# A change to a kernel

A Trainium2 kernel in raw Bass. Each change is traced through the code before it is run; then its result is given, and at the end why.

## The inputs

From the reference program:

~~~python
kernel_name = 'mk_prb_d1_jaxref_r4_9ba0bd'
~~~

The reference program's inputs, by name, type and shape:

~~~text
L0_attn_hidden_states: float32 [1, 2048, 512]
L0_attn_Wq: float32 [512, 384]
L0_attn_Wk: float32 [512, 384]
L0_attn_Wv: float32 [512, 768]
L0_attn_Wa: float32 [512, 6]
L0_attn_Wb: float32 [512, 6]
L0_attn_Wg: float32 [512, 768]
L0_attn_Wo: float32 [768, 512]
L0_attn_conv_wq: float32 [384, 4]
L0_attn_conv_wk: float32 [384, 4]
L0_attn_conv_wv: float32 [768, 4]
L0_attn_A_log: float32 [6]
L0_attn_dt_bias: float32 [6]
L0_attn_norm_weight: float32 [128]
L0_ffn_gate_cp: float32 [8134]
L0_ffn_up_cp: float32 [8134]
L0_ffn_down_cp: float32 [8134]
~~~

## The kernel

This version passes the check below. Parts that the changes do not touch are left out, as marked.

~~~python
import concourse.bass as bass
from concourse import mybir
from contextlib import ExitStack
import numpy as np
F32 = mybir.dt.float32
F16 = mybir.dt.float16
BF16 = mybir.dt.bfloat16
U8 = mybir.dt.uint8
ALU = mybir.AluOpType
ACT = mybir.ActivationFunctionType
T_ALL, D = 2048, 512
HB = D // 128
ST = 512
NST = T_ALL // ST
CH = 128
NCH = ST // CH
NH, DK, DV = 6, 64, 128
NPAIR = NH // 2
KD, VD = NH * DK, NH * DV
TAPS = 4
NQK = 2 * KD // 128
NV = VD // 128
NBLK = NQK + NV
WCOLS = 2 * KD + 2 * VD
EPS = 1e-5
INTER = 2048
IB = INTER // 128
SUB = 32
NSUB = CH // SUB
W_SCALE = 64.0
NCP = max(16, int(INTER * D / 128.9))
NCOL = INTER * D // 128
NCR = NCOL // 128
MID = 64
NW = 8
# ... lines 36 to 42 stand in the diff
KQ_HEADS = ((0, 2), (1, 3), (4,), (5,))
def spline_shapes():
    n = NCOL * 128
    t = np.linspace(0.0, NCP - 1.0, n, dtype=np.float64)
    i = np.clip(np.floor(t).astype(np.int64), 0, NCP - 2)
    first = i.reshape(NCOL, 128)[:, 0]
    knot = (i.reshape(NCOL, 128) == first[:, None]).sum(axis=1)
    step = (NCP - 1.0) / (n - 1)
    start = t.reshape(NCOL, 128)[:, 0] - first
    frac = (start + MID * step).astype(np.float32).reshape(128, NCR)
    powers = np.stack([((np.arange(128) - MID) * step) ** k for k in range(4)])
    hi = powers.astype(np.float16)
    lo = (powers - hi).astype(np.float16)
    shift = np.arange(NCOL) - first
    cuts = [0] + [int(c) for c in np.nonzero(np.diff(shift))[0] + 1] + [NCOL]
    runs = [(a, b, int(first[a])) for a, b in zip(cuts[:-1], cuts[1:])]
# ... lines 59 to 62 left out
def group_shapes(knot, start, powers, step):
# ... lines 64 to 84 left out
    hi = basis.astype(np.float16)
    own = kn[member].transpose(1, 0, 2).reshape(128, NG, 1)
    before = (own > sample.reshape(1, NG, NW)).reshape(128, NG * NW)
# ... lines 88 to 91 left out
class At:
    def __init__(self, reg, off):
        self.reg, self.off = reg, off
    def val(self, per, n):
        assert self.first() or self.off * per + n > 0
        return self.off * per + n if self.reg is None else self.reg * per + (self.off * per + n)
    def idx(self):
        return self.off if self.reg is None else self.reg + self.off
    def first(self):
        return self.reg is None and self.off == 0
class Steps:
    def __init__(self, per):
        self.per, self.n = per, 0
    def start(self, at):
        assert self.n in (0, self.per), (self.n, self.per)
        self.at, self.n = at, 0
# ... lines 108 to 110 left out
def bank_uses():
# ... lines 112 to 141 left out
            order += [(6, ("QS", c, 0)), (7, ("QS", c, 1)), (4, ("dS", c)), (5, ("AU", c, 0)), (6, ("AU", c, 1))]
    per, table = [0] * 8, {}
    for bank, u in order:
# ... lines 145 to 172 stand in the diff
        self.pieces = [(A.Wk, 0, 0), (A.Wq, 0, KD)]
        self.pieces += [(A.Wg, 384 * i, 2 * KD + VD + 384 * i) for i in range(2)]
        self.pieces += [(A.Wv, 384 * i, 2 * KD + 384 * i) for i in range(2)]
    def parts(self, i):
        P = self.P
        if i < len(self.pieces):
            col = self.pieces[i][2]
            return (self.stage[i % NSTG].rearrange("p (b n) -> p b n", b=HB),
# ... lines 181 to 187 left out
    def load_piece(self, eng, i):
        if i >= NSTG:
            eng.wait_ge(self.lo_done, self.count(i - NSTG))
        if i < len(self.pieces):
            w, c0, _ = self.pieces[i]
# ... lines 193 to 197 left out
    def load_decay_weights(self, sp):
        sp.dma_start(self.ab_stage[:, :, 0:NH], self.A.Wa.rearrange("(b p) n -> p b n", p=128)).then_inc(self.ab_in, 16)
        sp.dma_start(self.ab_stage[:, :, NH:2 * NH], self.A.Wb.rearrange("(b p) n -> p b n", p=128)).then_inc(self.ab_in, 16)
    def load_small(self, sp):
        A, P, small_in = self.A, self.P, self.small_in
        sp.dma_start(P.dtb[:], A.dt_bias.partition_broadcast(128)).then_inc(small_in, 16)
        sp.dma_start(P.nega[:], A.A_log.partition_broadcast(128)).then_inc(small_in, 16)
# ... lines 205 to 207 left out
        sp.dma_start(P.taps[:, NQK:NBLK, :], A.cwv.rearrange("(b p) t -> p b t", p=128)).then_inc(small_in, 16)
        sp.dma_start(self.nw[:], A.nw.rearrange("(p a) -> p a", a=1)).then_inc(small_in, 16)
        sp.dma_start(self.frac[:, 0, :], A.frac).then_inc(small_in, 16)
    SMALL = 16 * (2 + 2 * NPAIR + 3)
    def pad_control_points(self, sp):
        A, scr, padded = self.A, self.scr, self.padded
        for m, cp in enumerate((A.gate_cp, A.up_cp, A.down_cp)):
            row = cp.rearrange("(a n) -> a n", a=1)
            sp.dma_start(scr.pad[m:m + 1, 1:1 + NCP], row).then_inc(padded, 16)
            sp.dma_start(scr.pad[m:m + 1, 0:1], row[:, 0:1]).then_inc(padded, 16)
            for e in range(2):
                sp.dma_start(scr.pad[m:m + 1, 1 + NCP + e:2 + NCP + e], row[:, NCP - 1:NCP]).then_inc(padded, 16)
    def gather_control_points(self, sp):
        scr, runs = self.scr, self.A.runs
        sp.wait_ge(self.padded, 12 * 16)
        for c0, c1, j0 in runs:
            src = bass.AP(tensor=scr.pad.tensor, offset=scr.pad.offset + j0,
# ... lines 225 to 240 stand in the diff
    def piece_high(self, act, i):
        act.wait_ge(self.staged[i % NSTG], 16 * (i // NSTG + 1))
        src, hi, _ = self.parts(i)
        if i == len(self.pieces):
            act.wait_ge(self.small_in, self.SMALL)
            self.nc.scalar.activation(self.nw_s[:], self.nw[:], ACT.Copy, scale=W_SCALE).then_inc(self.nw_ready, 1)
            act.wait_ge(self.nw_ready, 1)
        scale = W_SCALE if i < len(self.pieces) else self.nw_s[:]
        self.nc.scalar.activation(hi, src, ACT.Copy, scale=scale).then_inc(self.hi_done, 1)
    def decay_rates(self, act):
        P = self.P
# ... lines 252 to 255 left out
    def decay_weights_low(self, dve):
        dve.wait_ge(self.hi_done, 3)
        self.nc.vector.scalar_tensor_tensor(out=self.P.wab_lo[:], in0=self.ab_stage[:], scalar=W_SCALE, in1=self.P.wab_hi[:],
                                            op0=ALU.mult, op1=ALU.subtract).then_inc(self.lo_done, 1)
    def piece_low(self, dve, i):
        dve.wait_ge(self.hi_done, self.count(i))
        src, hi, lo = self.parts(i)
        scale = W_SCALE if i < len(self.pieces) else self.nw_s[:]
# ... lines 264 to 307 stand in the diff
        def made(ins):
            n[0] += 1
# ... lines 310 to 330 left out
def attend(nc, A, scr, P, nst=NST):
    uses, per = bank_uses()
    with ExitStack() as ctx:
        def sb(name, shape, dt=F32):
            return ctx.enter_context(nc.sbuf_tensor(name, shape, dt))
        def sem(name):
            return ctx.enter_context(nc.semaphore(name))
# ... lines 338 to 341 left out
        raw = sb("raw", [128, 3, ST + TAPS - 1])
        cv = sb("cv", [128, 2, ST])
# ... lines 344 to 359 left out
        inv = sb("inv", [128, 3, SUB * SUB])
# ... lines 361 to 393 left out
        dve_step, t32_step = sem("dve_step"), sem("t32_step")
        halo_used, raw_ready, cv_ready, silu_done, sq_ready = (
            sem("halo_used"), sem("raw_ready"), sem("cv_ready"), sem("silu_done"), sem("sq_ready"))
# ... lines 397 to 399 left out
        diag_ready, t_placed, w_placed = sem("diag_ready"), sem("t_placed"), sem("w_placed")
# ... lines 401 to 404 left out
        prep = Preparation(nc, A, scr, P, sb, sem,
                           [BA[:, 0, NCHH // 2 * i:NCHH // 2 * (i + 1), :].rearrange("p i c -> p (i c)") for i in range(2)]
                           + [V[:, NCH // 2 * i:NCH // 2 * (i + 1), :, :].rearrange("p c h d -> p (c h d)") for i in range(2)],
                           inv[:].rearrange("p i c -> p (i c)"), W[:].rearrange("p i c -> p (i c)"), T1)
        late_full, late_done = sem("late_full"), sem("late_done")
        ODD = (slice(SUB, 2 * SUB), slice(3 * SUB, 4 * SUB))
        EVEN = (slice(0, SUB), slice(2 * SUB, 3 * SUB))
        TOP, BOTTOM = slice(0, 64), slice(64, 128)
# ... lines 413 to 419 stand in the diff
        x_v = A.x.rearrange("(s t p) d -> s p t d", t=NCH, p=128)
        y_v = scr.y.rearrange("(s t p) d -> s t p d", t=NCH, p=128)
        xr_v = A.x.rearrange("(s t p) d -> s t p d", t=NCH, p=128)
# ... lines 423 to 433 left out
        def _(pe):
# ... lines 435 to 445 left out
            def ln_transposes(s, tiles):
                if not s.first():
                    pe.wait_ge(downs.picked, NCH * (s.idx() - 1) + (2 if tiles[0] == 0 else 3))
# ... lines 449 to 508 left out
            def chunk_scores(s, c):
                if c == 0:
                    pe.wait_ge(silu_done, s.val(NBLK, NQK))
                for p, heads in enumerate(KQ_HEADS):
                    ps, f = claim(("KQ", c, p), s)
                    for k, h in enumerate(heads):
                        rows = slice(DK * (h % 2), DK * (h % 2) + DK)
# ... lines 516 to 524 left out
            def solve(s):
                pe.wait_ge(t32_step, s.val(T32_STEPS, T32_STEPS - 1))
                for k in range(NCH + 3):
# ... lines 528 to 554 left out
                    c, c2 = k - 2, k - 3
# ... lines 556 to 579 left out
            def state_products(s, c, name, which):
                out = [claim((name, c, hf), s) for hf in range(2)]
                for h in range(NH):
                    rows = slice(DK * (h % 2), DK * (h % 2) + DK)
# ... lines 584 to 717 left out
        def _(dve):
# ... lines 719 to 750 left out
            def link(ins):
                n = steps.next()
                ins.then_inc(dve_step, 1)
                dve.wait_ge(dve_step, n)
# ... lines 755 to 827 left out
            def invert_blocks(s):
                t32.start(s)
                def step(ins):
# ... lines 831 to 846 left out
                for j in range(SUB - 1):
                    n = SUB - 1 - j
                    todo = []
                    for k in range(2):
                        c0, c1 = half * k, min(half * (k + 1), j + 1)
# ... lines 852 to 975 left out
            def recur(b, c, following=None):
# ... lines 977 to 990 left out
                downs.pick(dve, NCH * b.idx() + c, SCRATCH)
                state(b, c)
                if following is not None and c == 0:
                    ln_moments(following)
# ... lines 995 to 1000 stand in the diff
                residual(b, NCH - 2)
                og_part(b, NCH - 1)
# ... lines 1003 to 1013 left out
            dve.wait_ge(prep.small_in, prep.SMALL)
            dve.wait_ge(prep.nega_ready, 2)
            dve.wait_ge(prep.const_made, CONSTANTS)
# ... lines 1017 to 1042 left out
        def _(act):
            sc = nc.scalar
            def xn_high(s, tiles):
                if not s.first() and tiles[0] == 0:
                    act.wait_ge(spilled, s.val(32, 0))
                for t in tiles:
                    filled(act, ("ln", t), s)
                    ps, _ = out_of(("ln", t))
# ... lines 1051 to 1058 left out
            def gates(s, c, h):
# ... lines 1060 to 1063 left out
                ps, d = out_of(u)
                sc.activation(gate[:, c, 384 * h:384 * h + 384], ps[:, 0:384], ACT.Silu, scale=1.0 / W_SCALE).then_inc(d, 1)
            def raw_out(s, n):
# ... lines 1067 to 1072 stand in the diff
                    act.wait_ge(raw_ready, s.val(NBLK, n - 2))
                    if 3 <= n < NQK + 3:
                        act.wait_ge(cv_ready, s.val(NQK, n - 2))
                    else:
                        act.wait_ge(v_conv, s.val(NV, (n - 2 if n < 3 else n - NQK - 2)))
                sc.activation(raw[:, n % 3, TAPS - 1:], ps[:], ACT.Copy, scale=1.0 / W_SCALE).then_inc(d, 1)
            def v_taps(s, n):
                i = n - NQK
                ready(act, ("blk", n), s)
                act.wait_ge(silu_done, s.val(NBLK, n - 1))
# ... lines 1083 to 1091 left out
                act.wait_ge(raw_ready, s.val(NBLK, n + 1))
# ... lines 1093 to 1116 left out
            def decay_exps(s):
# ... lines 1118 to 1121 left out
                for r in range(2):
                    rows = slice(DK * r, DK * r + DK)
# ... lines 1124 to 1132 left out
            def take_diagonals(s, c):
# ... lines 1134 to 1138 left out
                for q in range(NSUB):
                    rows = slice(SUB * q, SUB * q + SUB)
                    ins = sc.activation(diag[rows, NH * c:NH * c + NH, :], BA[rows, 0, NH * c:NH * c + NH, rows], ACT.Copy)
                ins.then_inc(diag_ready, 1)
            def place_inverses(s):
                act.wait_ge(t32_step, s.val(T32_STEPS, T32_STEPS - 1))
                for q in range(2):
                    rows = slice(SUB * q, SUB * q + SUB)
# ... lines 1147 to 1219 left out
            def og_high(s, c):
                for hf in range(2):
                    u = ("OT", c, hf)
                    filled(act, u, s)
                    ps, _ = out_of(u)
# ... lines 1225 to 1267 left out
        def _(pool):
# ... lines 1269 to 1272 left out
            def spill(s):
# ... lines 1274 to 1276 left out
                pool.dma_start(scr.xl[s.idx()], x_lo[:].rearrange("p b c -> p (b c)")).then_inc(spilled, 16)
# ... lines 1278 to 1280 left out
            def halo(s, n):
                ready(pool, ("blk", n), s)
                g_.tensor_tensor(out=raw[:, n % 3, 0:TAPS - 1], in0=P.halo[:, n, :], in1=P.zeros[:], op=ALU.add).then_inc(halo_used, 1)
                pool.wait_ge(halo_used, s.val(NBLK, n + 1))
                g_.tensor_tensor(out=P.halo[:, n, :], in0=raw[:, n % 3, ST:ST + TAPS - 1], in1=P.zeros[:], op=ALU.add).then_inc(raw_ready, 1)
            def add_taps(s, n):
# ... lines 1287 to 1289 left out
                g_.tensor_tensor(out=c, in0=c, in1=tp[:, 0, :], op=ALU.add).then_inc(tap_step, 1)
# ... lines 1291 to 1293 left out
                g_.tensor_tensor(out=tp[:, 1, :], in0=tp[:, 1, :], in1=tp[:, 2, :], op=ALU.add).then_inc(tap_step, 1)
                pool.wait_ge(tap_step, s.val(2 * NV, 2 * i + 2))
                g_.tensor_tensor(out=c, in0=c, in1=tp[:, 1, :], op=ALU.add).then_inc(v_conv, 1)
            def square(s, n):
                pool.wait_ge(silu_done, s.val(NBLK, n + 1))
                src = kq[:, n % NPAIR, n // NPAIR, :]
                g_.tensor_tensor(out=square_of(n), in0=src, in1=src, op=ALU.mult).then_inc(sq_ready, 1)
            def masked_g(s, c):
                if c >= 2:
                    filled(pool, ("D", c - 2, 1), s)
                elif not s.first():
                    pool.wait_ge(downs.picked, NCH * s.idx())
                g_.tensor_tensor(out=gm[c % 2], in0=P.upto[:].unsqueeze(1).broadcast_to([128, NH, CH]),
                                 in1=g[:, c, :].unsqueeze(2).broadcast_to([128, NH, CH]), op=ALU.mult).then_inc(gm_ready, 1)
            def mask_weights(s, c):
                ready(pool, ("KQ", c, len(KQ_HEADS) - 1), s)
                a = BA[:, 1, NH * c:NH * c + NH, :]
                g_.tensor_tensor(out=a, in0=a, in1=P.upto[:].unsqueeze(1).broadcast_to([128, NH, CH]),
                                 op=ALU.mult).then_inc(a_masked, 1)
            def local(s):
                for n in range(NQK):
                    halo(s, n)
                    if n == 4:
                        pool.wait_ge(g_ready, s.val(1, 1))
# ... lines 1318 to 1327 stand in the diff
                                 op=ALU.pow).then_inc(nk_ready, 1)
                for c in range(NCH - 1):
                    mask_weights(s, c)
                halo(s, NQK)
                for n in range(NQK, NBLK):
                    add_taps(s, n)
                    if s.first() and n == NBLK - 3:
                        pool.wait_ge(prep.coef_out, prep.COEF_OUT)
                        g_.memset(W[:], 0.0).then_inc(prep.cleared, 1)
                mask_weights(s, NCH - 1)
                if s.first():
                    pool.wait_ge(prep.cleared, 1)
                pool.wait_ge(a_masked, s.val(NCH, NCH))
                pool.wait_ge(t32_step, s.val(T32_STEPS, T32_STEPS))
                for n, q in enumerate((2, 3, 0, 1)):
# ... lines 1343 to 1355 stand in the diff
            prep.constants(pool)
            g_.memset(diag[:], 0.0).then_inc(prep.diag_cleared, 1)
# ... lines 1358 to 1360 left out
            for r in range(nst - 1):
                s, b = At(None, r + 1), At(None, r)
                beside(b, 0)
                ln_scale(s)
                norm_scale(b, 0)
# ... lines 1366 to 1376 stand in the diff
                beside(b, c)
                norm_scale(b, c)
            pool.wait_ge(og_ready, b.val(NCH, NCH))
            downs.low(pool, NCH * b.idx() + NCH - 1)
        @block.sync
        def _(sp):
# ... lines 1383 to 1406 left out
            prep.store_coefficients(sp)
            downs.load_powers(sp)
            samples.load_constants(sp)
            for r in range(nst - 1):
                s, b = At(None, r + 1), At(None, r)
                load_x(s, b)
# ... lines 1413 to 1434 stand in the diff
            sp.wait_ge(v_conv, b.val(NV, NV))
            sp.wait_ge(t32_step, b.val(T32_STEPS, 3))
            for c in range(2):
                downs.load(sp, NCH * b.idx() + c)
            for c in range(2, NCH):
                downs.load(sp, NCH * b.idx() + c)
# ... lines 1441 to 1448 left out
            sp.wait_ge(samples.kept, 32)
            sp.wait_ge(downs.down_stored, 32 * nst)
# ... lines 1451 to 1455 left out
def feed(nc, A, scr, nst=NST):
    with ExitStack() as ctx:
        def sb(name, shape, dt=F32):
            return ctx.enter_context(nc.sbuf_tensor(name, shape, dt))
        def sem(name):
            return ctx.enter_context(nc.semaphore(name))
# ... lines 1462 to 1470 left out
        dw = sb("dw", [128, IB, 2, D], F16)
# ... lines 1472 to 1476 left out
        it = sb("it", [128, 2, IB, ST], F16)
        its = (it[:], dn[:].rearrange("p i a d -> p (i a d)").rearrange("p (a i c) -> p a i c", a=2, i=IB))
# ... lines 1479 to 1482 left out
        member = sb("member", [128, IB], mybir.dt.uint32)
        ident = sb("fident", [128, 128])
# ... lines 1485 to 1491 stand in the diff
        moved = [sem(f"moved{n}") for n in range(MOVES)]
        gate_made, up_made, sg_ready, h_ready, hi_ready, it_ready = (
# ... lines 1494 to 1496 left out
        y_v = scr.y.rearrange("(s t p) d -> s t p d", t=NCH, p=128)
        o_v = A.out.rearrange("(n p) d -> n p d", p=128)
# ... lines 1499 to 1507 left out
        def _(sp):
            def load_x(s):
                if not s.first():
                    sp.wait_ge(feat_made, s.val(NP, 0))
                sp.dma_start(x_hi[:].rearrange("p b c -> p (b c)"), scr.xh[s.idx()]).then_inc(x_in, 16)
                sp.dma_start(x_lo[:].rearrange("p b c -> p (b c)"), scr.xl[s.idx()]).then_inc(x_in, 16)
            def move(s, n):
                g, b = n // HB, n % HB
                sp.wait_ge(feat_lo, s.val(NP, n + 1))
                for part, half in ((f_hi, 0), (f_lo, 64)):
                    sp.dma_start(f[half + NF * b:half + NF * (b + 1), s.idx() % 2, 8 * g:8 * g + 8, :],
                                 part[:, n % MOVES, :]).then_inc(moved[n % MOVES], 16)
# ... lines 1520 to 1523 left out
            for m in range(2):
                sp.dma_start(cf[:, m].rearrange("p c f -> p (c f)"), scr.cf[m]).then_inc(features_in, 16)
# ... lines 1526 to 1542 left out
        def _(pool):
# ... lines 1544 to 1548 left out
            def gather(out, g, src, arrived):
                pool.indirect_dma_start(out, None, src, bass.IndirectOffsetOnAxis(ap=member[:, g:g + 1], axis=0)
                                        ).then_inc(arrived, 16)
            g_.memset(ident[:], 0.0).then_inc(ident_made, 1)
            pool.wait_ge(ident_made, 1)
            g_.affine_select(out=ident[:], in_=ident[:], compare_op=ALU.not_equal, fill=1.0, base=0,
# ... lines 1555 to 1561 stand in the diff
        @block.tensor
        def _(pe):
            def features(s, n):
                g, b, ps = n // HB, n % HB, pf[n % 2]
# ... lines 1566 to 1574 left out
            def turn_coefficients(n):
                m, k0 = n % 2, 4 * (n // 2)
                flat = cf[:, m].rearrange("p c f -> p (c f)")
# ... lines 1578 to 1581 left out
            def gate_up(s, i, m):
                ps, made, read = ((pg[i % 2], gate_made, sg_ready), (pu[i % 2], up_made, h_ready))[m]
                if not (s.first() and i < 2):
                    pe.wait_ge(read, s.val(IB, i - 1))
# ... lines 1586 to 1589 left out
                    for n in range(MOVES):
                        pe.wait_ge(moved[n], s.val(32 * NG8, 32 * (i // 8 + 1)))
                moving = f[:, s.idx() % 2, i, :]
# ... lines 1593 to 1600 stand in the diff
                    pe.wait_ge(it_ready, s.val(IB, 4 * j + 4))
                ps, tok, inner = pd[t % 2], slice(CH * t, CH * t + CH), its[s.idx() % 2]
                for i in range(4 * j, 4 * j + 4):
                    nc.tensor.matmul(ps[:], inner[:, 0, i, tok], dw[:, i, 0, :], start=i == 0, stop=False)
                    nc.tensor.matmul(ps[:], inner[:, 0, i, tok], dw[:, i, 1, :], start=False, stop=False)
                    ins = nc.tensor.matmul(ps[:], inner[:, 1, i, tok], dw[:, i, 0, :], start=False, stop=i == IB - 1)
                if j == 3:
                    ins.then_inc(down_made, 1)
            def groups(s, before, following):
# ... lines 1610 to 1632 left out
        def _(act):
            sc = nc.scalar
            act.dma_start(member[:], A.member).then_inc(member_in, 16)
# ... lines 1636 to 1657 left out
            def groups(s, following):
# ... lines 1659 to 1675 left out
        def _(dve):
# ... lines 1677 to 1704 left out
            def groups(s, before, following):
# ... lines 1706 to 1727 left out
class Arrays:
    def __init__(self, aps, out, runs):
        self.x = aps["x"].rearrange("a t d -> (a t) d")
        self.out = out.rearrange("a t d -> (a t) d")
        self.Wq, self.Wk, self.Wv, self.Wg, self.Wo = (aps[n] for n in ("Wq", "Wk", "Wv", "Wg", "Wo"))
        self.Wa, self.Wb, self.A_log, self.dt_bias, self.nw = (aps[n] for n in ("Wa", "Wb", "A_log", "dt_bias", "nw"))
        self.cwq, self.cwk, self.cwv = (aps[n] for n in ("cwq", "cwk", "cwv"))
        self.gate_cp, self.up_cp, self.down_cp = (aps[n] for n in ("gate_cp", "up_cp", "down_cp"))
        self.frac, self.later, self.powers = (aps[n] for n in ("frac", "later", "powers"))
        self.basis_hi, self.basis_lo, self.offsets, self.picks, self.member = (
            aps[n] for n in ("basis_hi", "basis_lo", "offsets", "picks", "member"))
        self.runs = runs
class Scratch:
    def __init__(self, dram):
        self.pad, self.ctrl = dram("pad", [3, NCP + 3]), dram("ctrl_cols", [3, 5, NCOL])
        self.rows = dram("coef_rows", [INTER, ROW])
        self.grouped, self.cf = dram("coef_grouped", [128, IB, ROW]), dram("coef_features", [2, 128, NG * NF])
        self.coef = dram("coef_down", [2, 4, 2, NCOL], F16)
        self.down = dram("down_rows", [INTER, 2 * D], F16)
        self.y = dram("y_attn", [T_ALL, D])
        self.xh, self.xl = dram("xn_hi", [NST, 128, HB * ST], F16), dram("xn_lo", [NST, 128, HB * ST], F16)
class Samples:
# ... lines 1750 to 1788 stand in the diff
                sp.wait_ge(self.grouped[n], 16 * NCH)
        sp.dma_start(self.rows, self.scr.grouped.rearrange("p g n -> p (g n)")).then_inc(self.rows_in, 16)
        sp.dma_start(self.offset, self.A.offsets.rearrange("(c e) -> c e", e=NW).partition_broadcast(128)).then_inc(self.rows_in, 16)
    def keep(self, sp, m):
        sp.wait_ge(self.selected, 2 * (m + 1))
        sp.dma_start(self.scr.cf[m], self.cf.rearrange("p c f -> p (c f)")).then_inc(self.kept, 16)
    def batch(self, pool, m, c):
        g = self.nc.gpsimd
        def link(ins):
            self.n += 1
            ins.then_inc(self.sampled, 1)
            pool.wait_ge(self.sampled, self.n)
# ... lines 1801 to 1804 left out
        first = sum(self.BATCHES[:c])
        for step in range(first, first + self.BATCHES[c]):
# ... lines 1807 to 1816 left out
    def select(self, dve, m):
        dve.wait_ge(self.sampled, self.STEPS * (m + 1))
        v = self.nc.vector
        v.copy_predicated(self.cf[:, :, 4:8], self.past, self.cubic[:, :, m, 0, :]).then_inc(self.selected, 1)
        v.copy_predicated(self.cf[:, :, 8:NF], self.before, self.early).then_inc(self.selected, 1)
class Downs:
    def __init__(self, nc, A, scr, sb, sem, eg, diag, vT, inv):
        self.nc, self.A, self.scr = nc, A, scr
        halves = eg[:].rearrange("p a h c -> p (a h c)")[0:12, DV * NCH:].bitcast(F16)
        self.coef = halves.rearrange("k (n a c) -> k n a c", n=2, a=2)
        spare = diag[:].rearrange("p c i -> p (c i)")[:, 512:768]
        self.later_in = spare.bitcast(mybir.dt.uint32).rearrange("p (n w) -> p n w", n=2)
        self.later = spare.bitcast(U8).rearrange("p (n c) -> p n c", n=2)
        self.wt = vT[:, 0:2, :]
        self.dn = inv[:, 1:3, :].rearrange("p i c -> p (i c)").bitcast(F16).rearrange("p (b a n) -> p b a n", b=IB, a=2)
        self.powers = sb("powers", [12, 128], F16)
        self.coef_in, self.powers_in = [sem(f"coef_in{n}") for n in range(2)], sem("powers_in")
        self.poly_made, self.first_copied, self.picked, self.w_hi_made, self.w_made, self.down_stored = (
            sem(n) for n in ("poly_made", "first_copied", "picked", "w_hi_made", "w_made", "down_stored"))
    def load_powers(self, sp):
        sp.dma_start(self.powers[:], self.A.powers).then_inc(self.powers_in, 16)
    def load(self, sp, n):
        if n >= 2:
            sp.wait_ge(self.picked, n - 1)
        cols = slice(512 * n, 512 * (n + 1))
        for row, part in ((0, 0), (4, 0), (8, 1)):
            sp.dma_start(self.coef[row:row + 4, n % 2], self.scr.coef[part, :, :, cols]).then_inc(self.coef_in[n % 2], 16)
        sp.dma_start(self.later_in[:, n % 2, :], self.A.later[:, 128 * n:128 * (n + 1)]).then_inc(self.coef_in[n % 2], 16)
# ... lines 1845 to 1853 left out
    def first(self, act, n, banks):
        act.wait_ge(self.poly_made, n + 1)
        if n >= 2:
            act.wait_ge(self.w_made, n - 1)
        self.nc.scalar.activation(self.wt[:, n % 2, :], banks[0][:], ACT.Copy).then_inc(self.first_copied, 1)
# ... lines 1859 to 1875 left out
    def store(self, sp, b):
        sp.wait_ge(self.w_made, NCH * (b + 1))
        rows = self.scr.down.rearrange("(b p) (a n) -> p b a n", p=128, a=2)
        for a in range(2):
            sp.dma_start(rows[:, :, a, 128 * b:128 * b + 128], self.dn[:, :, a, :]).then_inc(self.down_stored, 16)
class Persistent:
    def __init__(self, sb):
        self.w_hi, self.w_lo = sb("w_hi", [128, HB, WCOLS], F16), sb("w_lo", [128, HB, WCOLS], F16)
        self.wo_hi, self.wo_lo = sb("wo_hi", [128, NH, D], F16), sb("wo_lo", [128, NH, D], F16)
        self.wab_hi, self.wab_lo = sb("wab_hi", [128, HB, 2 * NH], F16), sb("wab_lo", [128, HB, 2 * NH], F16)
        self.taps, self.dtb, self.nega = sb("taps", [128, NBLK, TAPS]), sb("dtb", [128, NH]), sb("nega", [128, NH])
        self.ident, self.ones, self.after, self.upto = (sb(n, [128, 128]) for n in ("ident", "ones", "after", "upto"))
        self.pair = sb("pair", [128, 2])
        self.mhalf, self.phalf = sb("mhalf", [128, NCH * NH]), sb("phalf", [128, NCH * NH])
        self.S, self.halo, self.zeros = (
            sb("S", [128, NPAIR, DV]), sb("halo", [128, NBLK, TAPS - 1]), sb("zeros", [128, TAPS - 1]))
def build(nc, A, nst=NST):
    def dram(name, shape, dt=F32):
        return nc.dram_tensor(name, shape, dt, kind="Internal").ap()
    scr = Scratch(dram)
    with ExitStack() as ctx:
        def sb(name, shape, dt=F32):
            return ctx.enter_context(nc.sbuf_tensor(name, shape, dt))
        P = Persistent(sb)
# ... lines 1900 to 1905 left out
def kernel(**inputs):
# ... lines 1907 to 1910 left out
    runs, consts = spline_shapes()
    arrays.update(consts)
    aps = {n: nc.dram_tensor(f"in_{n}", a.shape, mybir.dt.from_np(a.dtype), kind="ExternalInput").ap()
# ... lines 1914 to 1918 left out
~~~

## The check

Each version is built for the chip and then run in the instruction-level simulator with its race detector on. The run must end, and the outputs must be finite and agree with the reference within bounds. A version can fail by a data race, a semaphore race, a deadlock, NaN or inf, wrong values, a read of memory that it has not written, or a refusal by the build. The simulator fills memory that was never written with NaN and refuses most reads of bytes that still belong to an earlier tile. The race detector takes semaphore waits and drains, with what follows from them, as order. Queue order serves between TensorE's matmuls and transposes, except in the row-tile case below; on another engine it does not order a compute instruction's write after an earlier compute instruction's read, whatever the distance. It also counts as data races, when nothing orders them, two engines on one PSUM bank and 32-partition quadrant, reads included; two matmuls from different row tiles of one tiling mode into one bank and quadrant; and two Pool instructions in which different Q7 cores both read or both write the same 16 partitions, the cores being counted from each operand's start partition. A wait on an engine's compute instruction covers its earlier compute instructions. Most reads of SBUF or PSUM bytes last written under another tensor's name are refused, padding included.

## Change 1, to the kernel above

~~~diff
--- before.py
+++ after.py
@@ -36,7 +36,7 @@
 NF = 8 + NW
 NP = IB // 2
 NG8 = IB // 8
-ROW = HB * 3 * 2 * 4
+ROW = HB * 2 * 2 * 4
 HALF = NH // 2 * 128
 NG = IB * HB
 NSTG = 4
@@ -145,28 +145,72 @@
         table[u] = (bank, per[bank])
         per[bank] += 1
     return table, per
+class Cubics:
+    def __init__(self, nc, step, ctrl, frac, co, t, d):
+        self.nc, self.step, self.n = nc, step, 0
+        self.p = [ctrl[:, :, k:k + 2, :] for k in range(4)]
+        self.frac, self.c, self.t, self.d = frac, co, t, d
+        self.u = frac.unsqueeze(1).broadcast_to([128, ctrl.shape[1], 2, NCR])
+    def link(self, dve, ins):
+        self.n += 1
+        ins.then_inc(self.step, 1)
+        dve.wait_ge(self.step, self.n)
+    def slopes(self, dve):
+        v, link, stt = self.nc.vector, self.link, self.nc.vector.scalar_tensor_tensor
+        p0, p1, p2, p3 = self.p
+        c1, c2, c3 = self.c
+        t1, t2 = self.t
+        link(dve, v.tensor_scalar(self.frac[:, 1, :], self.frac[:, 0, :], -1.0, None, ALU.add))
+        link(dve, v.tensor_tensor(t1, p1, p2, ALU.subtract))
+        link(dve, v.tensor_tensor(t2, p3, p0, ALU.subtract))
+        link(dve, v.tensor_scalar(t2, t2, 0.5, None, ALU.mult))
+        link(dve, stt(out=c3, in0=t1, scalar=1.5, in1=t2, op0=ALU.mult, op1=ALU.add))
+        link(dve, v.tensor_tensor(t2, p2, p0, ALU.subtract))
+        link(dve, v.tensor_scalar(c1, t2, 0.5, None, ALU.mult))
+        link(dve, stt(out=t1, in0=p1, scalar=-2.5, in1=p0, op0=ALU.mult, op1=ALU.add))
+        link(dve, stt(out=t1, in0=p2, scalar=2.0, in1=t1, op0=ALU.mult, op1=ALU.add))
+        link(dve, stt(out=c2, in0=p3, scalar=-0.5, in1=t1, op0=ALU.mult, op1=ALU.add))
+    def shifted(self, dve):
+        v, link, stt = self.nc.vector, self.link, self.nc.vector.scalar_tensor_tensor
+        c1, c2, c3 = self.c
+        t1, t2 = self.t
+        d0, d1, d2, d3 = self.d
+        link(dve, v.tensor_tensor(t1, c3, self.u, ALU.mult))
+        link(dve, stt(out=d2, in0=t1, scalar=3.0, in1=c2, op0=ALU.mult, op1=ALU.add))
+        link(dve, v.tensor_tensor(t2, d2, c2, ALU.add))
+        link(dve, v.tensor_tensor(t2, t2, self.u, ALU.mult))
+        link(dve, v.tensor_tensor(d1, t2, c1, ALU.add))
+        link(dve, v.tensor_tensor(t1, t1, c2, ALU.add))
+        link(dve, v.tensor_tensor(t1, t1, self.u, ALU.mult))
+        link(dve, v.tensor_tensor(t1, t1, c1, ALU.add))
+        link(dve, v.tensor_copy(d3, c3))
+        link(dve, v.tensor_tensor(t1, t1, self.u, ALU.mult))
+        link(dve, v.tensor_tensor(d0, t1, self.p[1], ALU.add))
 class Preparation:
     def __init__(self, nc, A, scr, P, sb, sem, stage, spline, split, T1):
         self.nc, self.A, self.scr, self.P, self.T1 = nc, A, scr, P, T1
         self.stage = stage
         self.ab_stage = sb("ab_stage", [128, HB, 2 * NH])
         self.nw, self.nw_s = sb("nw", [128, 1]), sb("nw_s", [128, 1])
-        n, k = 3 * NCR, 0
+        k = 0
         def part(width):
             nonlocal k
             k += width
             return spline[:, k - width:k]
-        self.ctrl = part(5 * n).rearrange("p (m k r) -> p m k r", m=3, k=5)
-        self.co = part(6 * n).rearrange("p (k m a r) -> p k m a r", k=3, m=3, a=2)
-        self.t1, self.t2 = (part(2 * n).rearrange("p (m a r) -> p m a r", m=3, a=2) for _ in range(2))
+        self.ctrl = part(5 * NCR).rearrange("p (m k r) -> p m k r", m=1, k=5)
+        co = part(6 * NCR).rearrange("p (k m a r) -> p k m a r", k=3, m=1, a=2)
+        t = part(4 * NCR).rearrange("p (k m a r) -> p k m a r", k=2, m=1, a=2)
         self.frac = part(2 * NCR).rearrange("p (a r) -> p a r", a=2)
-        self.rows = split[:, 0:8 * n]
-        self.dcf = self.rows.rearrange("p (r m a k) -> p k m a r", k=4, m=3, a=2)
-        self.dsp = split[:, 8 * n:8 * n + 8 * NCR].bitcast(F16).rearrange("p (h a k r) -> p h (a k) r", h=2, k=4, a=2)
+        exact = part(8 * NCR)
+        self.exact = exact.rearrange("p (a k r) -> p (a k) r", a=2, k=4)
+        d = exact.rearrange("p (m a k r) -> p k m a r", m=1, a=2, k=4)
+        self.dsp = split[:, 0:8 * NCR].bitcast(F16).rearrange("p (h a k r) -> p h (a k) r", h=2, k=4, a=2)
+        self.cubics = Cubics(nc, sem("sp_step"), self.ctrl, self.frac, [co[:, k] for k in range(3)],
+                             [t[:, k] for k in range(2)], [d[:, k] for k in range(4)])
         self.staged = [sem(f"staged{i}") for i in range(NSTG)]
         self.ab_in, self.small_in, self.hi_done, self.lo_done = sem("ab_in"), sem("small_in"), sem("hi_done"), sem("lo_done")
         self.const_made, self.padded, self.gathered = sem("const_made"), sem("padded"), sem("gathered")
-        self.ctrl_in, self.sp_step, self.coef_out = sem("ctrl_in"), sem("sp_step"), sem("coef_out")
+        self.ctrl_in, self.coef_out = sem("ctrl_in"), sem("coef_out")
         self.nw_ready, self.nega_ready, self.coef_hi, self.coef_lo = (
             sem("nw_ready"), sem("nega_ready"), sem("coef_hi"), sem("coef_lo"))
         self.cleared, self.diag_cleared = sem("cleared"), sem("diag_cleared")
@@ -225,16 +269,14 @@
                           ap=[[NCP + 3, 3], [1, 5], [1, c1 - c0]])
             sp.dma_start(scr.ctrl[:, :, c0:c1], src, allow_slow_non_contiguous=c1 - c0 == 1).then_inc(self.gathered, 16)
         sp.wait_ge(self.gathered, 16 * len(runs))
-        for m in range(3):
-            sp.dma_start(self.ctrl[:, m, :, :], scr.ctrl[m].rearrange("k (q r) -> q k r", r=NCR)).then_inc(self.ctrl_in, 16)
+        sp.dma_start(self.ctrl[:, 0, :, :], scr.ctrl[2].rearrange("k (q r) -> q k r", r=NCR)).then_inc(self.ctrl_in, 16)
     def store_coefficients(self, sp):
         sp.wait_ge(self.coef_lo, 1)
-        sp.dma_start(self.scr.rows.rearrange("(q i) n -> q (i n)", q=128), self.rows).then_inc(self.coef_out, 16)
         for a in range(2):
             for part in range(2):
                 sp.dma_start(self.scr.coef[part, :, a, :].rearrange("k (q r) -> q k r", r=NCR),
                              self.dsp[:, part, 4 * a:4 * a + 4, :]).then_inc(self.coef_out, 16)
-    COEF_OUT = 16 * (1 + 4)
+    COEF_OUT = 16 * 4
     def decay_weights_high(self, act):
         act.wait_ge(self.ab_in, 32)
         self.nc.scalar.activation(self.P.wab_hi[:], self.ab_stage[:], ACT.Copy, scale=W_SCALE).then_inc(self.hi_done, 1)
@@ -264,44 +306,15 @@
         self.nc.vector.scalar_tensor_tensor(out=lo, in0=src, scalar=scale, in1=hi,
                                             op0=ALU.mult, op1=ALU.subtract).then_inc(self.lo_done, 1)
     def spline_coefficients(self, dve):
-        nc, ctrl, co, t1, t2, dcf, dsp = self.nc, self.ctrl, self.co, self.t1, self.t2, self.dcf, self.dsp
-        step = [0]
-        def link(ins):
-            step[0] += 1
-            ins.then_inc(self.sp_step, 1)
-            dve.wait_ge(self.sp_step, step[0])
+        v, hi, lo = self.nc.vector, self.dsp[:, 0], self.dsp[:, 1]
         dve.wait_ge(self.small_in, self.SMALL)
-        link(nc.vector.tensor_scalar(self.frac[:, 1, :], self.frac[:, 0, :], -1.0, None, ALU.add))
-        dve.wait_ge(self.ctrl_in, 48)
-        stt = nc.vector.scalar_tensor_tensor
-        p0, p1, p2, p3 = (ctrl[:, :, k:k + 2, :] for k in range(4))
-        u = self.frac.unsqueeze(1).broadcast_to([128, 3, 2, NCR])
-        c1, c2, c3 = (co[:, k, :, :, :] for k in range(3))
-        d0, d1, d2, d3 = (dcf[:, k, :, :, :] for k in range(4))
-        link(nc.vector.tensor_tensor(t1, p1, p2, ALU.subtract))
-        link(nc.vector.tensor_tensor(t2, p3, p0, ALU.subtract))
-        link(nc.vector.tensor_scalar(t2, t2, 0.5, None, ALU.mult))
-        link(stt(out=c3, in0=t1, scalar=1.5, in1=t2, op0=ALU.mult, op1=ALU.add))
-        link(nc.vector.tensor_tensor(t2, p2, p0, ALU.subtract))
-        link(nc.vector.tensor_scalar(c1, t2, 0.5, None, ALU.mult))
-        link(stt(out=t1, in0=p1, scalar=-2.5, in1=p0, op0=ALU.mult, op1=ALU.add))
-        link(stt(out=t1, in0=p2, scalar=2.0, in1=t1, op0=ALU.mult, op1=ALU.add))
-        link(stt(out=c2, in0=p3, scalar=-0.5, in1=t1, op0=ALU.mult, op1=ALU.add))
-        link(nc.vector.tensor_tensor(t1, c3, u, ALU.mult))
-        link(stt(out=d2, in0=t1, scalar=3.0, in1=c2, op0=ALU.mult, op1=ALU.add))
-        link(nc.vector.tensor_tensor(t2, d2, c2, ALU.add))
-        link(nc.vector.tensor_tensor(t2, t2, u, ALU.mult))
-        link(nc.vector.tensor_tensor(d1, t2, c1, ALU.add))
-        link(nc.vector.tensor_tensor(t1, t1, c2, ALU.add))
-        link(nc.vector.tensor_tensor(t1, t1, u, ALU.mult))
-        link(nc.vector.tensor_tensor(t1, t1, c1, ALU.add))
-        link(nc.vector.tensor_copy(d3, c3))
-        link(nc.vector.tensor_tensor(t1, t1, u, ALU.mult))
-        link(nc.vector.tensor_tensor(d0, t1, p1, ALU.add))
-        exact, hi, lo = self.rows.rearrange("p (r m x) -> p m x r", m=3, x=8)[:, 2], dsp[:, 0], dsp[:, 1]
-        nc.vector.tensor_scalar(hi, exact, W_SCALE, None, ALU.mult).then_inc(self.coef_hi, 1)
+        dve.wait_ge(self.ctrl_in, 16)
+        self.cubics.slopes(dve)
+        self.cubics.shifted(dve)
+        v.tensor_scalar(hi, self.exact, W_SCALE, None, ALU.mult).then_inc(self.coef_hi, 1)
         dve.wait_ge(self.coef_hi, 1)
-        stt(out=lo, in0=exact, scalar=W_SCALE, in1=hi, op0=ALU.mult, op1=ALU.subtract).then_inc(self.coef_lo, 1)
+        v.scalar_tensor_tensor(out=lo, in0=self.exact, scalar=W_SCALE, in1=hi,
+                               op0=ALU.mult, op1=ALU.subtract).then_inc(self.coef_lo, 1)
     def constants(self, pool):
         P, const_made = self.P, self.const_made
         n = [0]
@@ -413,7 +426,7 @@
         LATE_BANK = uses[("X2", 0)][0]
         downs = Downs(nc, A, scr, sb, sem, eg, diag, vT, inv)
         SCRATCH = bank[0:2]
-        samples = Samples(nc, A, scr, sb, sem, raw, cv, inv)
+        samples = Samples(nc, A, scr, sb, sem, raw, cv, inv, prep.gathered)
         block = ctx.enter_context(nc.Block())
         def square_of(n):
             return sq[:, n, :] if n < NPAIR else xb[:, n - NPAIR, :]
@@ -995,6 +1008,11 @@
                 if c == 1:
                     og_part(b, c - 1)
                 outputs(b, c)
+                if b.first() and c == 0:
+                    dve.wait_ge(samples.ctrl_in, 48)
+                    samples.cubics.slopes(dve)
+                if b.first() and c == 1:
+                    samples.cubics.shifted(dve)
             def outputs_end(b):
                 mean_squares(b, NCH - 1)
                 gated(b, NCH - 1)
@@ -1067,6 +1085,8 @@
                 u = ("blk", n)
                 filled(act, u, s)
                 ps, d = out_of(u)
+                if n == 0 and s.idx() == 1:
+                    act.wait_ge(samples.rows_out, 16)
                 if n == 0 and s.idx() >= 2:
                     act.wait_ge(samples.selected, 2 * (s.idx() - 1))
                 if not (s.first() and n < 3):
@@ -1318,10 +1338,14 @@
                         masked_g(s, 0)
                     if n >= 2:
                         square(s, n - 2)
+                    if s.idx() == 1:
+                        samples.gather(pool, range(4 + n, 5 + n))
                 masked_g(s, 1)
                 square(s, NQK - 2)
                 square(s, NQK - 1)
                 for c in range(2, NCH):
+                    if s.idx() == 1:
+                        samples.gather(pool, range(8 + c, 9 + c))
                     masked_g(s, c)
                 ready(pool, ("sums",), s)
                 g_.tensor_tensor(out=nk[:], in0=sums[:, 3 * NCHH:4 * NCHH], in1=P.phalf[:, 0:NCHH],
@@ -1343,13 +1367,16 @@
                     rows = slice(SUB * q, SUB * q + SUB)
                     g_.tensor_copy(W[rows, :, rows], Wc[rows, 0:NCHH, :]).then_inc(w_placed, 1)
                     pool.wait_ge(w_placed, s.val(NSUB, n + 1))
+                if s.idx() == 1:
+                    samples.gather(pool, range(12, IB), paced=True)
             def beside(b, c):
                 if c >= 1:
                     pool.wait_ge(og_ready, b.val(NCH, c))
                 if c >= 1:
                     downs.low(pool, NCH * b.idx() + c - 1)
                 if b.first():
-                    samples.gather(pool, c)
+                    if c == NCH - 1:
+                        samples.gather(pool, range(1, 3))
                 elif b.idx() < nst - 1:
                     samples.batch(pool, b.idx() - 1, c)
             s0 = At(None, 0)
@@ -1366,11 +1393,15 @@
                 for c in range(1, NCH - 1):
                     beside(b, c)
                     norm_scale(b, c)
+                if r == 0:
+                    samples.gather(pool, range(0, 1))
                 spill(s)
                 beside(b, NCH - 1)
                 norm_scale(b, NCH - 1)
                 pool.wait_ge(og_ready, b.val(NCH, NCH))
                 downs.low(pool, NCH * b.idx() + NCH - 1)
+                if r == 0:
+                    samples.gather(pool, range(3, 4))
                 local(s)
             b = At(None, nst - 1)
             for c in range(NCH):
@@ -1413,22 +1444,29 @@
                 sp.wait_ge(t32_step, b.val(T32_STEPS, 3))
                 for c in range(2):
                     downs.load(sp, NCH * b.idx() + c)
-                if r >= 1:
-                    sp.wait_ge(silu_done, b.val(NBLK, NBLK))
+                if r == 1:
+                    samples.group(sp, range(12, IB))
+                sp.wait_ge(silu_done, b.val(NBLK, NBLK))
+                if r == 0:
+                    samples.load_control(sp)
+                else:
                     samples.load_rows(sp, r - 1)
-                for c in range(NCH):
-                    if r == 0:
-                        samples.group(sp, c)
-                    if c < 2:
-                        downs.load(sp, NCH * b.idx() + 2 + c)
+                for c in range(2):
+                    downs.load(sp, NCH * b.idx() + 2 + c)
+                if r == 0:
+                    samples.store_rows(sp)
                 for c in range(NCH - 2):
                     store_y(b, c)
                     load_residual(b, c + 2)
+                if r == 0:
+                    samples.group(sp, range(0, 4))
                 downs.store(sp, b.idx())
                 if r >= 1:
                     samples.keep(sp, r - 1)
                 store_y(b, NCH - 2)
                 load_residual(s, 0)
+                if r == 0:
+                    samples.group(sp, range(4, 12))
                 store_y(b, NCH - 1)
                 load_residual(s, 1)
             b = At(None, nst - 1)
@@ -1485,7 +1523,7 @@
         member_in = sem("member_in")
         basis_in = sem("basis_in")
         x_in, y_in, y_out = sem("fx_in"), [sem(f"y_in{i}") for i in range(2)], [sem(f"out{i}") for i in range(2)]
-        down_in = sem("down_in")
+        down_in = [sem(f"down_in{j}") for j in range(IB // 4)]
         features_in, turned_made, ident_made = sem("features_in"), sem("turned_made"), sem("ident_made")
         turned_hi, turned_lo, hi_copied, lo_copied = sem("turned_hi"), sem("turned_lo"), sem("hi_copied"), sem("lo_copied")
         feat_made, feat_hi, feat_lo = sem("feat_made"), sem("feat_hi"), sem("feat_lo")
@@ -1555,7 +1593,9 @@
                              pattern=[[-1, 128]], channel_multiplier=1).then_inc(ident_made, 1)
             pool.wait_ge(member_in, 16)
             for g in range(IB):
-                gather(dw[:, g].rearrange("p a n -> p (a n)"), g, scr.down, down_in)
+                if g >= 2:
+                    pool.wait_ge(down_in[(g - 2) // 4], 16 * ((g - 2) % 4 + 1))
+                gather(dw[:, g].rearrange("p a n -> p (a n)"), g, scr.down, down_in[g // 4])
             for s in range(nst):
                 for t in range(NCH):
                     load_y(At(None, s), t)
@@ -1593,8 +1633,8 @@
                 nc.tensor.matmul(ps[:], c_hi[:, m, i, :], moving, start=True, stop=False)
                 nc.tensor.matmul(ps[:], c_lo[:, m, i, :], moving, start=False, stop=True).then_inc(made, 1)
             def down(s, t, j):
-                if s.first() and t == 0 and j == 0:
-                    pe.wait_ge(down_in, 16 * IB)
+                if s.first() and t == 0:
+                    pe.wait_ge(down_in[j], 64)
                 if j == 0 and not (s.first() and t < 2):
                     pe.wait_ge(down_read, s.val(NCH, t - 1))
                 if t == 0:
@@ -1750,39 +1790,59 @@
     POINTS = 6
     STEPS = 2 + 2 * POINTS
     BATCHES = (4, 3, 3, 2)
-    def __init__(self, nc, A, scr, sb, sem, raw, cv, inv):
-        self.nc, self.A, self.scr = nc, A, scr
+    def __init__(self, nc, A, scr, sb, sem, raw, cv, inv, columns):
+        self.nc, self.A, self.scr, self.columns = nc, A, scr, columns
         self.member, self.piece = sb("member_of", [128, IB], mybir.dt.uint32), sb("piece", [128, NCH, ROW])
         self.picks = sb("picks", [128, NG * (NW + 4) // 4], mybir.dt.uint32)
         masks = self.picks[:].bitcast(U8)
         self.before = masks[:, 0:NG * NW].rearrange("p (c e) -> p c e", e=NW)
         self.past = masks[:, NG * NW:].rearrange("p (c k) -> p c k", k=4)
         self.rows = raw[:].rearrange("p a c -> p (a c)")[:, 0:IB * ROW]
-        self.cubic = self.rows.rearrange("p (c m a k) -> p c m a k", m=3, a=2, k=4)
+        self.cubic = self.rows.rearrange("p (c m a k) -> p c m a k", m=2, a=2, k=4)
         self.early, self.offset = (cv[:, n, :].rearrange("p (c e) -> p c e", e=NW) for n in range(2))
         self.cf = inv[:, 0, :].rearrange("p (c f) -> p c f", f=NF)
         self.consts_in, self.rows_in, self.sampled, self.selected, self.kept = (
             sem(n) for n in ("consts_in", "rows_in", "sampled", "selected", "kept"))
+        flat = cv[:].rearrange("p a c -> p (a c)")
+        self.ctrl = flat[:, 0:10 * NCR].rearrange("p (m k r) -> p m k r", m=2, k=5)
+        self.frac = flat[:, 10 * NCR:12 * NCR].rearrange("p (a r) -> p a r", a=2)
+        four = inv[:, 0, :].rearrange("p (k m a r) -> p k m a r", k=4, m=2, a=2)
+        t2 = flat[:, 12 * NCR:16 * NCR].rearrange("p (m a r) -> p m a r", m=2, a=2)
+        d = self.rows.rearrange("p (r m a k) -> p k m a r", m=2, a=2, k=4)
+        self.ctrl_in, self.cubic_done, self.rows_out = sem("rows_ctrl_in"), sem("cubic_step"), sem("rows_out")
+        self.cubics = Cubics(nc, self.cubic_done, self.ctrl, self.frac, [four[:, k] for k in range(3)],
+                             [four[:, 3], t2], [d[:, k] for k in range(4)])
         self.gathered = [sem(f"gathered{n}") for n in range(NCH)]
         self.grouped = [sem(f"grouped{n}") for n in range(NCH)]
         self.n = 0
     def load_constants(self, sp):
         sp.dma_start(self.member[:], self.A.member).then_inc(self.consts_in, 16)
         sp.dma_start(self.picks[:], self.A.picks).then_inc(self.consts_in, 16)
-    def gather(self, pool, c):
-        if c == 0:
-            pool.wait_ge(self.consts_in, 32)
-        for n in range(NCH):
-            g = NCH * c + n
-            if c >= 1:
-                pool.wait_ge(self.grouped[n], 16 * c)
-            pool.indirect_dma_start(self.piece[:, n, :], None, self.scr.rows,
+    def load_control(self, sp):
+        sp.wait_ge(self.columns, 16 * len(self.A.runs))
+        for m in range(2):
+            sp.dma_start(self.ctrl[:, m, :, :], self.scr.ctrl[m].rearrange("k (q r) -> q k r", r=NCR)).then_inc(self.ctrl_in, 16)
+        sp.dma_start(self.frac[:, 0, :], self.A.frac).then_inc(self.ctrl_in, 16)
+    CUBIC_STEPS = 10 + 11
+    def store_rows(self, sp):
+        sp.wait_ge(self.cubic_done, self.CUBIC_STEPS)
+        sp.dma_start(self.scr.rows.rearrange("(q i) n -> q (i n)", q=128), self.rows).then_inc(self.rows_out, 16)
+    def gather(self, pool, groups, paced=False):
+        for g in groups:
+            if g == 0:
+                pool.wait_ge(self.consts_in, 32)
+                pool.wait_ge(self.rows_out, 16)
+            elif paced:
+                pool.wait_ge(self.gathered[(g - 1) % NCH], 16 * ((g - 1) // NCH + 1))
+            if g >= NCH:
+                pool.wait_ge(self.grouped[g % NCH], 16 * (g // NCH))
+            pool.indirect_dma_start(self.piece[:, g % NCH, :], None, self.scr.rows,
                                     bass.IndirectOffsetOnAxis(ap=self.member[:, g:g + 1], axis=0)
-                                    ).then_inc(self.gathered[n], 16)
-    def group(self, sp, c):
-        for n in range(NCH):
-            sp.wait_ge(self.gathered[n], 16 * (c + 1))
-            sp.dma_start(self.scr.grouped[:, NCH * c + n, :], self.piece[:, n, :]).then_inc(self.grouped[n], 16)
+                                    ).then_inc(self.gathered[g % NCH], 16)
+    def group(self, sp, groups):
+        for g in groups:
+            sp.wait_ge(self.gathered[g % NCH], 16 * (g // NCH + 1))
+            sp.dma_start(self.scr.grouped[:, g, :], self.piece[:, g % NCH, :]).then_inc(self.grouped[g % NCH], 16)
     def load_rows(self, sp, m):
         if m == 0:
             for n in range(NCH):
~~~

### Trace

1. Hunks in order.
 - `ROW` falls from 96 to 64; `Cubics` is new (`slopes`, `shifted`).
 - `Preparation` keeps only matrix 2: buffers in `inv`, `dsp` in `W`, `ctrl_in` 16, `COEF_OUT` 64.
 - `samples` receives `prep.gathered`; DVE runs its cubics inside `recur(0, 0)` and `recur(0, 1)`.
 - ACT `raw_out` waits on `rows_out`; Pool spreads the 16 gathers over `r == 0` and `local(1)`.
 - Sync reorders `load_control`, `store_rows` and `group`.
 - Feed: `down_in` becomes four semaphores, the Pool gathers are paced, and PE waits per `j`.
 - `Samples`: views in `cv`, `raw` and `inv[:, 0]`; new `rows_ctrl_in`, `cubic_step`, `rows_out`.

2. Sizes. NCOL = 2048·512/128 = 8192, so NCR = 64. Preparation takes 320 + 384 + 256 + 128 + 512 = 1600 of the 3072 floats of `inv`. `dsp` takes 512 floats of `W`, which is 1024 halves = 2·2·4·64. In `Samples`, `flat` holds 640 + 128 + 256 = 1024, exactly `cv`. `four` is 4·2·2·64 = 1024, exactly `inv[:, 0]`. `rows` is 16·64 = 1024 of the 1545 floats of `raw`, and `d` gives r = 64. `scr.rows` as `(q i) n -> q (i n)` gives 16·64 = 1024. All shapes match.

3. Preparation's counts. `ctrl_in` gets one DMA, 16, and DVE waits 16. `coef_out` gets four, 64, and `COEF_OUT` is 64, so Pool's memset of `W` follows the stores. `frac[:, 0]` still arrives under `small_in`. The arithmetic is the old sequence of 21 instructions, each linked by its own wait. The last read of `exact` in `inv` is the `lo` instruction, whose `coef_lo` DVE does not itself wait on; the DVE start-up that follows is left out, so nothing is concluded there.

4. Could `load_control` overwrite `cv` while block 0 still uses it? Sync first does `sp.wait_ge(silu_done, b.val(NBLK, NBLK))`, which is every silu of block 0. The convolution writes and the tap sums feed those silus, so `cv` and the reads of `raw` behind them are finished. `scr.ctrl` is covered by `self.columns`.

5. DVE's new writes. `dve.wait_ge(samples.ctrl_in, 48)` matches three DMAs (two of `ctrl`, one of `frac`) and carries the silu order with it. `slopes` writes `t2`, `frac[:, 1]` and `inv[:, 0]`; `outputs(b, 0)` precedes it, and those products depend on the placed inverses of block 0. `shifted` writes `raw` under the same order. `CUBIC_STEPS` is 10 + 11 = 21; counting `shifted` gives t1, d2, t2, t2, d1, t1, t1, t1, d3, t1, d0 = 11. It agrees.

6. Who next touches `raw` and `cv`? ACT block 1 waits `rows_out` 16, and `store_rows` follows `cubic_done` 21. Pool's halo follows `ready(pool, ("blk", n), s)`, behind ACT's write. DVE's own block 1 writes follow waits on each cubic step.

7. Deadlock question, r = 0. Sync: loads 0 and 1, `load_control`, loads 2 and 3 (`picked` 1 and 2), `store_rows`. DVE picks before it waits on `ctrl_in`, and `load_control` precedes load 2, so neither blocks the other. Pool's `gather(0)` waits on `rows_out` only after `norm_scale(b, 2)`, whereas the cubics finish at c = 1. `group(0..3)` needs gather 3, issued just after the last `downs.low`, on which `downs.store` depended already.

8. `local(1)`: gathers 4 to 9 for n = 0..5, 10 and 11 for c = 2, 3, then 12 to 15. Gather 4 waits `grouped[0]` 16, gather 8 waits 32 from `group(4)`, gather 12 waits 48 from `group(8)`. Sync runs `group(4..11)` then, and `group(12..15)` at r = 1 before `load_rows(0)`. Each slot has its own `gathered[n]` with one DMA in flight; `paced` for g = 12 waits `gathered[3]` 48, which only gather 11 can complete. No cycle appears in the printed lines.

9. Feed pacing. Gathers 0 and 1 are issued with no wait, both with `.then_inc(arrived, 16)` on `down_in[0]`. At g = 2: `pool.wait_ge(down_in[(g - 2) // 4], 16 * ((g - 2) % 4 + 1))`, that is `down_in[0]` ≥ 16. Can different increments meet it? Gather 0 and gather 1 are both in flight, nothing orders their completions, and 16 may come from either, or from a mix of both.

10. Further trips. g = 3 waits for 32 with gathers 0, 1 and 2 issued, so any two can supply it. g = 4 waits for 48 with four issued. g = 5 waits for 64, the full count, which is clean. g = 6 waits `down_in[1]` ≥ 16 with gathers 4 and 5 outstanding: the same pattern again, up to the last group (g = 14 with 12 and 13).

11. Does the shared Pool queue order them? The Trainium skill's DMA page says DMAs through one engine or queue are not ordered, and that when two DMAs in flight share a semaphore, a wait meant for the earlier can pass on the later one's increments; it advises one semaphore per slot. No other wait separates gathers 0 and 1. The old code waited once for `16 * IB`, the full sum, which had no such ambiguity.

12. Does the race harm data? The gathers write distinct `dw[:, g]`, and PE waits `down_in[j]` ≥ 64, the full sum of its four gathers, so values are safe. The semaphore rule concerns the wait itself, however: the pacing waits at g = 2, 3, 4 can each be met by different increments.

13. Weighing. The attend side closes, its riskiest new access being `shifted` into `raw`, held by `ctrl_in` and `rows_out`. The single fault is the pacing wait on `down_in[0]` at g = 2, present on every schedule. The forecast is a semaphore race in feed; the doubt is whether the detector treats DMA completions of one Pool queue as ordered.

Verdict before the run: it fails with a semaphore race (chance of passing: 32 in 100).

### Result

The version failed with a data race.

~~~text
RaceCondition: Serialization hazard (Pool instruction with Q7 core 4 reading SBUF partitions 64-79 then Pool instruction with Q7 core 0 reading SBUF partitions 64-79): the earlier instruction completes at semaphore $193 >= 48 and engine Pool has only waited for $193 >= 32 when the current instruction issues; two Q7 cores both reading, or both writing, the same 16 SBUF partitions at the same time can corrupt data and hang the Pool engine (seen on trn2 hardware). Make the Pool engine wait for the earlier instruction's completion before it issues the current one.
Earlier instruction:
I-8226 :  PL DMACopy out=[dt.float32@piece_set:[[256, 128], [1, 64]]] in=[dt.float32@coef_rows_set:[[64, 2048], [1, 64]], dt.uint32@member_of_set+8:[[16, 128], [1, 1]], R[Pool_last_index_8224]] queue=qPoolDynamic mode=Copy oob_is_err=True cce_op=AluOpType.bypass single_packet=False ant_dge_precooked=False  update:S[gathered0]+=16
Current instruction:
I-8327 :  PL TensorCopy wait:S[t32_step]>=194 out=[dt.float32@W_set+196672:[[3072, 32], [128, 24], [1, 32]]] in=[dt.float32@inv_set+198656:[[3072, 32], [1, 768]]]  update:S[w_placed]++1
~~~

## Trying a fix

The message pairs I-8226, gather 8 (`member_of_set+8`, third increment of `gathered0`, hence 48), with I-8327, the first `W` copy in `local(1)`. The gather's operands start at partition 0, so core 4 reads partitions 64-79. The copy starts at `q = 2`, partition 64, so core 0 reads them. Pool knows only 32, through `grouped[0]`. The line `samples.gather(pool, range(8 + c, 9 + c))`, with its twin for 4 to 9, leaves gathers 8 to 11 in flight there. Pool needs all four `gathered` counts at 48 before the copies; waiting just there keeps the earlier overlap. Gathers 12 to 15 follow the `w_placed` waits. Separately, steps 9 and 10 found ambiguous `down_in` waits in feed; waiting for every issued gather mends them.

~~~diff
--- before.py
+++ after.py
@@ -1364,4 +1364,7 @@
                 pool.wait_ge(a_masked, s.val(NCH, NCH))
                 pool.wait_ge(t32_step, s.val(T32_STEPS, T32_STEPS))
+                if s.idx() == 1:
+                    for arrived in samples.gathered:
+                        pool.wait_ge(arrived, 16 * 3)
                 for n, q in enumerate((2, 3, 0, 1)):
                     rows = slice(SUB * q, SUB * q + SUB)
@@ -1594,6 +1597,6 @@
             pool.wait_ge(member_in, 16)
             for g in range(IB):
-                if g >= 2:
-                    pool.wait_ge(down_in[(g - 2) // 4], 16 * ((g - 2) % 4 + 1))
+                if g >= 1:
+                    pool.wait_ge(down_in[(g - 1) // 4], 16 * ((g - 1) % 4 + 1))
                 gather(dw[:, g].rearrange("p a n -> p (a n)"), g, scr.down, down_in[g // 4])
             for s in range(nst):
~~~

Each `gathered` semaphore has exactly three increments of 16 issued before the copies, so 48 is reachable and a full count. Gathers 8 to 11 have then already been issued, so no cycle arises. In feed each wait is the whole sum issued on its semaphore, and every later increment follows it; pacing remains, one gather deep. The remaining risk is a fault later in the run, such as a Pool operand starting off partition 0 in a left-out line while a gather is in flight. Chance of passing: 80 in 100.

The patched version passed the check.

The run confirms that the version passes with both edits; it was not run on a chip. The four waits before the `W` copies cure the reported fault and remove no part of the change. They give up letting gathers 8 to 11 run on beside those copies. In feed, waiting from g = 1 orders more than needed: one gather in flight where the change meant two. No run was made without that hunk, so the run does not show that the check needs it.

## Why change 1 failed

The stated check decides: two Pool instructions may not have different Q7 cores reading the same 16 partitions unless a wait or an explicit drain orders the second after the first. In the passing kernel Sync's `group` waits preceded `load_residual`, so the protection was likely the chain through `residual` to `t32_step`, on which Pool waits; the body of `residual` is left out. A chip could be harmed, since the hazard is real on trn2.

The trace in hindsight. Step 8 followed the moved gathers for slots, counts and deadlock, and step 13 then declared "The attend side closes". Neither compared the gathers' index read with the Pool copies that follow. The printed `pool.wait_ge(self.grouped[g % NCH], 16 * (g // NCH))` covers only the gather four earlier, and `rows = slice(SUB * q, SUB * q + SUB)` with q = 2 starts at partition 64.

Steps 9 to 12 named a second fault, the shared `down_in` waits. The arithmetic there holds. Whether the detector would have reported it was not run. The patched version does not have it: each wait asks for the whole sum issued so far on its semaphore, and later increments come after the wait. Step 13's "single fault" and its forecast of a semaphore race in feed were wrong, since the run failed with a data race in attend.

To carry over. When an indirect DMA is added or moved on the Pool queue, list every Pool instruction that Pool issues before a wait, direct or through other engines, covers the DMA's completion. Compare reads with reads and writes with writes, counting the cores from each operand's start partition. A copy whose input starts at partition 64 conflicts with an index read over all 128 partitions that is still in flight.
